# A change to a kernel

A Trainium2 kernel in raw Bass. Each change is traced through the code before it is run; then its result is given, and at the end why.

## The inputs

The reference program's inputs, by name, type and shape:

~~~text
L0_attn_x: float32 [8, 512, 128]
L0_attn_ln1_w: float32 [128]
L0_attn_Wq: float32 [128, 128]
L0_attn_Wk: float32 [128, 128]
L0_attn_Wv: float32 [128, 128]
L0_attn_rel_bias: float32 [32, 16]
L0_attn_scale: float32 [16]
L0_attn_Wo: float32 [128, 128]
L0_attn_ln2_w: float32 [128]
L0_attn_W1: float32 [128, 512]
L0_attn_W2: float32 [512, 128]
L0_ffn_router_w: float32 [8, 128]
L0_ffn_gate_w: float32 [8, 352, 128]
L0_ffn_up_w: float32 [8, 352, 128]
L0_ffn_down_w: float32 [8, 128, 352]
~~~

## The kernel

This version passes the check below. Parts that the changes do not touch are left out, as marked.

~~~python
from contextlib import ExitStack
import numpy as np
import concourse.bass as bass
from concourse import mybir
ALU = mybir.AluOpType
ACT = mybir.ActivationFunctionType
AX = mybir.AxisListType.X
F32 = mybir.dt.float32
BF16 = mybir.dt.bfloat16
I32 = mybir.dt.int32
P = 128
NEG = -1.0e30
RING = 16
INNER = 8
ROWS = 72
UNITS = 5
GROUPS = 4
NU = UNITS * GROUPS
# ... lines 19 to 22 left out
PE_AT = (dict(val=1, turn0=4, turn1=8, xt=-5, qk0=-4, qk1=-2, rx=3, logits=4, vsum=1, o0=3, o1=3, yt=5, wo=6, zt=7, h0=8, h1=9, h2=10, h3=10, ffn_a=12, ffn=13, count=6, peel00=5, peel01=6, peel10=9, peel11=10),
    dict(rx=0, logits=1, vsum=0, count=3, o0=1, o1=2, yt=3, wo=5, zt=6, h0=7, h1=7, h2=7, h3=7, ffn_a=8, ffn=8))
ACT_AT = (dict(val=2, seed=1, xt=-6, qk0=-5, qk1=-2, out0=12, out1=1, rx=2, rexp=6, yt=4, ysq=12, zt=7, h0=8, h1=9, h2=10, h3=10, xb2=3, part0=4, half0=4, last0=6, part1=8, half1=9, last1=10, xar=-7, xa=1),
    dict(out1=0, rx=0, xb2=2, rexp=3, yt=4, zt=6, ysq=6, h0=6, h1=6, h2=7, h3=7, xa=3))
# ... lines 27 to 34 stand in the diff
PADS_AT = 32
STEPS = 16
M1_USES = ("rx", "logits", "vsum", "o0", "o1", "yt", "wo", "zt", "h0", "h1", "h2", "h3", "ffn", "count")
ROUTE_USES = ("rx", "logits", "count")
# ... lines 39 to 45 left out
def block_kernel(nc, x_d, ln1_d, wq_d, wk_d, wv_d, rel_d, scale_d, wo_d, ln2_d, w1_d, w2_d,
                 router_d, gate_d, up_d, down_d, out_d):
    NB, S, D = x_d.shape
    BUCKETS, H = rel_d.shape
    DH = D // H
    HID = w1_d.shape[1]
    E, I, _ = gate_d.shape
    T = S // P
    NT = NB * T
    NTOK = NB * S
    HC = HID // P
    IC = [(c * P, min(P, I - c * P)) for c in range((I + P - 1) // P)]
    REGION = NTOK + P
    DUMMY = E * REGION
    STILES = (2 * NTOK + E * (P - 1)) // P
    ROW = D + 2
    WEXP = 2 * I + len(IC) * P
# ... lines 63 to 74 left out
    with ExitStack() as ctx:
        def sb(name, shape, dt=F32):
            return ctx.enter_context(nc.sbuf_tensor(name, shape, dt))
        def sem(name):
            return ctx.enter_context(nc.semaphore(name))
        X = sb("X", [P, NT, D])
        XA = sb("XA", [P, T, D])
        WALL0 = 22528
        arena = sb("arena", [P, WALL0 + E * WEXP])
        KS = arena[:, 0:4096].bitcast(BF16).rearrange("p (h t) -> p h t", h=H)
        QS = arena[:, 4096:8192].bitcast(BF16).rearrange("p (h t) -> p h t", h=H)
# ... lines 86 to 90 left out
        QK = arena[:, WALL0 + 4608:WALL0 + 5632].rearrange("p (t c) -> p t c", t=T)
# ... lines 92 to 94 left out
        WALL = arena[:, WALL0:WALL0 + E * WEXP]
# ... lines 96 to 103 left out
        IDN = sb("IDN", [P, P])
# ... lines 105 to 126 left out
        STP = sb("STP", [P, 2, T, 6])
        MVP = sb("MVP", [P, 2, T, 2])
        SSY = sb("SSY", [P, T])
        RZ = sb("RZ", [P, 4, T])
# ... lines 131 to 135 left out
        XBA = sb("XBA", [P, 2, T, 2, ROW])
        XB = [XBA[:, r] for r in range(2)]
        XBT = sb("XBT", [P, S])
        R = 2 * T
# ... lines 140 to 144 left out
        MX = sb("MX", [P, 4, R])
        EX = sb("EX", [P, R, E + 1])
# ... lines 147 to 161 left out
        BR, CMR, RB = yw[0:H, 0:3 * P], yw[0:H, 3 * P:4 * P], ynw[0:H, 0:BUCKETS]
# ... lines 163 to 166 left out
        FLIP = h1w[:, 4 * TW:4 * TW + P]
# ... lines 168 to 171 left out
        XGA = sb("XGA", [P, INNER * ROW])
        YSA = sb("YSA", [P, INNER * D])
        XGB = arena[:, 8192:8192 + (RING - INNER) * ROW]
        YSB = arena[:, 8192 + (RING - INNER) * ROW:8192 + (RING - INNER) * (ROW + D)]
        XG = [a[:, ROW * r:ROW * (r + 1)] for a, n in ((XGA, INNER), (XGB, RING - INNER)) for r in range(n)]
        YS = [a[:, D * r:D * (r + 1)] for a, n in ((YSA, INNER), (YSB, RING - INNER)) for r in range(n)]
# ... lines 178 to 180 left out
        PADV = [a[:, 0:E * ROW].rearrange("p (e c) -> p e c", c=ROW) for a in (XGA, WSX)]
        NIC = len(IC)
        CHUNKS = [(P, 0, P * (NIC - 1)), (IC[-1][1], P * (NIC - 1), P * NIC)]
        WSEL = [arena[:, 2 * I * r:2 * I * (r + 1)] for r in range(4)]
# ... lines 185 to 192 stand in the diff
        M1S = [ctx.enter_context(nc.psum_tensor(f"M1{r}", [P, 512], F32)) for r in range(2)]
        x_in = [sem(f"x_in{i}") for i in range(4)]
        w_in = sem("w_in")
# ... lines 196 to 246 left out
        route_w = sem("route_w")
        idx_rdy = sem("idx_rdy")
        dest_rdy = sem("dest_rdy")
        scattered = [sem("scattered0"), sem("scattered1")]
# ... lines 251 to 253 left out
        table_rdy = sem("table_rdy")
        stg_in = [sem(f"stg_in{i}") for i in range(NST)]
        wt_full, wt_free = sem("wt_full"), sem("wt_free")
# ... lines 257 to 264 stand in the diff
        f_stat, f_rstd, f_ln = sem("f_stat"), sem("f_rstd"), sem("f_ln")
        f_out = [sem("f_out0"), sem("f_out1")]
        f_seed, f_sum, f_bn = sem("f_seed"), sem("f_sum"), sem("f_bn")
        f_dve_rstd, f_dve_ln = sem("f_dve_rstd"), sem("f_dve_ln")
        out_done = [sem("out_done0"), sem("out_done1")]
        assert EARLY * P <= 2 * (NTOK - 2 * S) - E * (P - 1)
        assert FIRST * P <= 2 * (NTOK - 4 * S) - E * (P - 1)
# ... lines 272 to 279 left out
        TAB_BANKS = [SC[:, k // 2, 512 * (k % 2):512 * (k % 2 + 1)] for k in range(4)] + [M1S[k % 2][:, :] for k in range(TABS - 4)]
# ... lines 281 to 301 left out
        def drained(body, k):
            return free1(body, k), use1(body, k) // 2 + 1
# ... lines 304 to 308 left out
        FY = [arena[:, 1024 * r:1024 * (r + 1)].rearrange("p (k t d) -> p k t d", k=2, t=T) for r in range(NB)]
        SUMS = [SC[:, 0, 0:512], SC[:, 0, 512:1024], SC[:, 1, 0:512], SC[:, 1, 512:1024], M0[:, :], OA[:, :], M1S[0][:, :], M1S[1][:, :]]
# ... lines 311 to 344 left out
        def copy_lot(copy, i):
# ... lines 346 to 352 left out
            for k, c0, n, at in todo:
                ins = copy(WALL[0:k, at:at + n], M0[0:k, c0:c0 + n])
            ins.then_inc(wt_free, 1)
# ... lines 356 to 367 left out
        def store(sp, b):
            if b in OUT_POOL:
                sp.wait_ge(f_out[1], OUT_POOL.index(b) + 1)
            else:
                sp.wait_ge(f_out[0], OUT_VECTOR.index(b) + 1)
            sp.dma_start(out_v[:, T * b:T * (b + 1), :], X[:, T * b:T * (b + 1), :]).then_inc(out_done[b % 2], 16)
# ... lines 374 to 377 left out
            return 16 * b + 4 * g + more, 12 * b + 3 * g - more
        def lots_at(b, n):
            u = NU * b + n
# ... lines 381 to 386 stand in the diff
            return range(NU if b < NB else STEPS if b == NB else EARLY - STEPS)
        def weights_offset(eng, s):
            return eng.value_load(SRI[0:1, 1, s:s + 1], min_val=0, max_val=(E - 1) * WEXP)
        @block.sync
        def _(sp):
            def load_x(i):
                sp.dma_start(X[:, HX * i:HX * (i + 1), :], x_v[:, HX * i:HX * (i + 1), :]).then_inc(x_in[i], 16)
            load_x(0)
            with nc.allow_non_contiguous_dma(reason="small vectors"):
                sp.dma_start(LNW[:, 0:1], ln1_d.rearrange("(h a) -> h a", a=1)).then_inc(w_in, 16)
                sp.dma_start(LNW[:, 1:2], ln2_d.rearrange("(h a) -> h a", a=1)).then_inc(w_in, 16)
                for n, w in enumerate((wq_d, wk_d, wv_d)):
                    sp.dma_start(WRAW[:, n * D:(n + 1) * D], w).then_inc(w_in, 16)
                sp.dma_start(RB[:, :], rel_d.rearrange("r h -> h r")).then_inc(rel_in, 16)
                sp.dma_start(SCP[:, :], scale_d.rearrange("(h a) -> h a", a=1)).then_inc(rel_in, 16)
                sp.dma_start(NWB[:, 0:H], bass.AP(scale_d.tensor, scale_d.offset, [[0, P], [1, H]])).then_inc(rel_in, 16)
# ... lines 403 to 507 left out
        def _(pe):
# ... lines 509 to 518 left out
            def keep_busy(n, bank=M1S[1]):
                for _ in range(n):
                    pe.matmul(bank[:, 0:2 * P], IDN[:, :], IDN[:, :].unsqueeze(1).broadcast_to([P, 2, P]), start=True, stop=True)
# ... lines 522 to 631 left out
            def ffn(body, tiles):
                take1(body, "ffn")
                M1 = bank1(body, "ffn")
                pe.wait_ge(*drained(body, "h3"))
                for t in tiles:
                    for c in range(HC):
                        mm = pe.matmul(M1[:, P * t:P * (t + 1)], H1T[:, c, P * t:P * (t + 1)], W2[:, c, :],
                                       start=c == 0, stop=c == HC - 1)
                return mm
            def on_m1(body, k):
                b = body - 2 if k in ROUTE_USES else body - 1
                take1(body, k)
                M1 = bank1(body, k)
                if k in ("o0", "o1"):
                    pe.wait_ge(o_out, 2 * b + 2)
                    for i in range(2):
                        t = 2 * int(k[1]) + i
                        for bank in range(2):
                            mm = pe.transpose(M1[:, 256 * i + P * bank:256 * i + P * (bank + 1)],
                                              OS[:, bank, P * t:P * (t + 1)], IDN[:, :])
                elif k == "vsum":
                    mm = pe.matmul(M1[0:1, 0:P], XSUM[:, b:b + 1], WQKV[:, 2 * D:3 * D], start=True, stop=True)
                elif k == "yt":
                    pe.wait_ge(yn_rdy, b + 1)
                    mm = turn4(M1, YN)
                elif k == "wo":
                    pe.wait_ge(*drained(body, "yt"))
                    if b == 0:
                        pe.wait_ge(w2_in, 16 * N_W2)
                    for t in range(T):
                        mm = pe.matmul(M1[:, P * t:P * (t + 1)], YT[:, P * t:P * (t + 1)], WO[:, :], start=True, stop=True)
                elif k == "zt":
                    pe.wait_ge(*drained(body, "wo"))
                    mm = turn4(M1, Y)
                elif k in ("h0", "h1", "h2", "h3"):
                    c = int(k[1])
                    pe.wait_ge(*drained(body, "zt"))
                    if b == 0 and c == 0:
                        pe.wait_ge(wq_rdy, 2)
                    mm = pe.matmul(M1[:, :], W1[:, P * c:P * (c + 1)], ZT[:, :], start=True, stop=True)
                elif k == "ffn":
                    mm = ffn(body, range(T // 2, T))
# ... lines 674 to 680 stand in the diff
                        mm = pe.matmul(M1[:, E * t:E * (t + 1)], XBT[:, P * t:P * (t + 1)], RT[:, :], start=True, stop=True)
                else:
                    pe.wait_ge(route_m, b // 2 + 1)
                    pe.matmul(M1[:, 0:R * E], TRI[:, :], MM[:, :, :].rearrange("p t e -> p (t e)"), start=True, stop=False,
                              skip_group_check=True)
                    for t in range(R):
                        mm = pe.matmul(M1[:, E * (t + 1):E * (R + 1)], ONES[:, :],
                                       MM[:, t, :].unsqueeze(1).broadcast_to([P, R - t, E]), start=False, stop=t == R - 1,
                                       skip_group_check=True)
                mm.then_inc(full1(body, k)[0], 1)
            def weights(i):
# ... lines 692 to 694 left out
                    pe.wait_ge(wt_free, i)
                pe.wait_ge(stg_in[i % NST], 16 * (i // NST + 1))
                for j, (kind, a, c) in enumerate(lots[i]):
# ... lines 698 to 746 stand in the diff
            keep_busy(2, OA)
            for i in range(2):
                pre_qk(0, i)
                keep_busy(2, OA)
            pre_val(0)
            keep_busy(9, OA)
# ... lines 753 to 779 left out
            PRE = PE_AT[0]
            for b in range(NB + 2):
                at = PE_AT[b >= NB]
                for n in positions(b):
# ... lines 784 to 810 left out
                    if 2 <= due(PRE["xt"], b, n) < NB:
                        pre_xt(due(PRE["xt"], b, n))
                    for i in range(2):
                        if 2 <= due(PRE[f"qk{i}"], b, n) < NB:
                            pre_qk(due(PRE[f"qk{i}"], b, n), i)
# ... lines 816 to 820 left out
                    for i in lots_at(b, n):
                        weights(i)
                    for s in early_tile(b, n):
# ... lines 824 to 832 stand in the diff
                    mm = pe.matmul(SUMS[b], IDN[:, :], FY[b][:, k, :, :].rearrange("p t d -> p (t d)"), start=k == 0, stop=k == 1)
                mm.then_inc(sum_full, 1)
        @block.scalar
        def _(act):
            def exp_unit(b, n):
                u = n % UNITS
                act.wait_ge(qk_done, NU * b + n + 1)
# ... lines 840 to 842 left out
                act.activation(EB[u], SC[:, n % 2, :], ACT.Exp).then_inc(exp_done, 1)
            def pre_copy(b, k):
                act.wait_ge(m0_full, USES0 * b + k + 1)
                if k == 0:
                    act.activation(XART[:, :], M0[:, :], ACT.Copy, accum_out=XSUM[:, b:b + 1]).then_inc(m0_free, 1)
                    return
                if k < 3:
# ... lines 850 to 853 left out
                    act.activation(SQ[:, ts, :], M0[:, :], ACT.Square).then_inc(m0_free, 1)
# ... lines 855 to 877 left out
            def norm(dst, b, r):
                for t in range(T):
                    i = T * b + t
                    ins = act.activation(dst[:, t, :], X[:, i, :], ACT.Identity, bias=NM0[:, r, i:i + 1], scale=RSR[:, r, i:i + 1])
# ... lines 882 to 887 left out
            def xa(b):
                if b > 0:
                    act.wait_ge(*drained(b, "wo"))
                norm(XA, b, 0).then_inc(xa_rdy, 1)
            def first_part(b, m):
# ... lines 893 to 895 left out
                act.activation(PP[:, m, 0, :], M0[:, :], ACT.Copy).then_inc(part1_rdy, 1)
            def second_part(b, m):
                act.wait_ge(rest_full, 4 * b + 2 * m + 1)
                act.activation(PP[:, m, 1, :], M0[:, :], ACT.Copy).then_inc(part2_rdy, 1)
            def third_part(b, m):
                act.wait_ge(rest_full, 4 * b + 2 * m + 2)
                act.activation(PP[:, m, 2, :], M0[:, :], ACT.Copy).then_inc(m0_free, 1)
            def out_bank(b, bank):
# ... lines 904 to 906 left out
                act.activation(OS[:, bank, :], OA[:, :], ACT.Copy).then_inc(o_out, 1)
            def evac(body, k):
                act.wait_ge(*full1(body, k))
# ... lines 910 to 933 stand in the diff
            PRE = ACT_AT[0]
            act.preload_act_table_set("natural_log_exp_and_others")
# ... lines 936 to 941 left out
            act.activation(CF[:, :], OA[:, 0:H], ACT.Exp).then_inc(cf_rdy, 1)
# ... lines 943 to 957 left out
            for b in range(NB + 2):
                at = ACT_AT[b >= NB]
                for n in positions(b):
                    for i in lots_at(*divmod(NU * b + n - 1, NU)):
# ... lines 962 to 965 left out
                                act.wait_ge(parts_out[m], 16 * NB)
                        copy_lot(act.copy, i)
# ... lines 968 to 975 stand in the diff
                        root_seeds(due(PRE["seed"], b, n))
                    if 1 <= due(PRE["val"], b, n) < NB:
                        pre_copy(due(PRE["val"], b, n), 3)
                    for m in range(2):
                        if 1 <= due(PRE[f"part{m}"], b, n) < NB:
                            first_part(due(PRE[f"part{m}"], b, n), m)
                        if 1 <= due(PRE[f"half{m}"], b, n) < NB:
                            second_part(due(PRE[f"half{m}"], b, n), m)
                        if 1 <= due(PRE[f"last{m}"], b, n) < NB:
                            third_part(due(PRE[f"last{m}"], b, n), m)
                    if 2 <= due(PRE["xar"], b, n) < NB:
                        xar(due(PRE["xar"], b, n))
                    for k, name in enumerate(("xt", "qk0", "qk1")):
# ... lines 989 to 998 left out
                    if n == at["ysq"] and 1 <= b <= NB:
                        act.wait_ge(*drained(b, "wo"))
                        if b >= 2:
                            act.wait_ge(yroot_rdy, b - 1)
                        for t in range(T):
                            ins = act.activation(A[:, t, :], Y[:, t, :], ACT.Square, accum_out=SSY[:, t:t + 1])
                        ins.then_inc(ssy_rdy, 1)
                    for k in uses(b):
                        if k in at and n == at[k]:
# ... lines 1008 to 1023 stand in the diff
                act.wait_ge(f_stat, 2 * q + 2)
                act.activation(y, MV[:, 2 * T * q:2 * T * (q + 1), 1], ACT.Ln, bias=FEPS[:, 0:1]).then_inc(f_seed, 1)
                act.wait_ge(f_seed, 2 * q + 1)
                act.activation(y, y, ACT.Exp, scale=-0.5).then_inc(f_seed, 1)
            def final_norm(b):
                rooted(act, b)
                for t in range(T):
                    i = T * b + t
                    ins = act.activation(FY[b][:, 0, t, :], summed(b, t), ACT.Identity, bias=NM0[:, 0, i:i + 1],
                                         scale=RSR[:, 0, i:i + 1])
                ins.then_inc(f_ln, 1)
# ... lines 1035 to 1045 left out
        def _(dve):
            steps = [0]
            def link(ins):
                steps[0] += 1
                ins.then_inc(dve_step, 1)
# ... lines 1051 to 1053 left out
            def x_moments(i0, i1):
                for i in range(i0, i1):
                    last = dve.bn_stats(ST[:, i, :], X[:, i, :])
                link(last)
                for i in range(i0, i1):
                    last = dve.bn_aggr(MV[:, i, :], ST[:, i, :])
# ... lines 1060 to 1133 left out
            def post(body, k):
# ... lines 1135 to 1155 left out
                elif k == "ffn":
                    dve.wait_ge(yroot_rdy, b + 1)
                    for t in range(T):
                        last = dve.scalar_tensor_tensor(A[:, t, :], M1[:, P * t:P * (t + 1)], RZ[:, 0, t:t + 1], Y[:, t, :],
# ... lines 1160 to 1162 left out
            def stats(src, r, done):
                for t in range(T):
                    last = dve.bn_stats(STP[:, r, t, :], src[:, t, :])
                link(last)
                for t in range(T):
                    last = dve.bn_aggr(MVP[:, r, t, :], STP[:, r, t, :])
                last.then_inc(done, 1)
            def take_logits(b):
                dve.wait_ge(*full1(b + 2, "logits"))
                dve.tensor_copy(LG[:, T * (b % 2):T * (b % 2 + 1), :].rearrange("p t e -> p (t e)"), bank1(b + 2, "logits")[:, 0:T * E]
                                ).then_inc(free1(b + 2, "logits"), 1)
            def top(b, k):
                if k == 0:
                    dve.wait_ge(*drained(b + 2, "logits"))
                lg = (LG, LG2)[k]
                link(dve.tensor_reduce(MX[:, k, :], lg[:, :, :], AX, ALU.max))
                link(dve.tensor_tensor(EQ[:, :, :], lg[:, :, :], bc(MX[:, k, :], [P, R, E]), ALU.is_equal))
                link(dve.tensor_tensor(EQ[:, :, :], EQ[:, :, :], REV[:, :, :], ALU.mult))
                link(dve.tensor_reduce(MX[:, 2, :], EQ[:, :, :], AX, ALU.max))
                link(dve.tensor_tensor(OH[:, k], EQ[:, :, :], bc(MX[:, 2, :], [P, R, E]), ALU.is_equal))
                if k == 0:
                    link(dve.scalar_tensor_tensor(LG2[:, :, :], OH[:, 0], NEG, LG[:, :, :], ALU.mult, ALU.add))
            def second_best(b):
                top(b, 1)
                dve.tensor_tensor(MM[:, :, :], OH[:, 0], OH[:, 1], ALU.add).then_inc(route_m, 1)
                dve.tensor_tensor(EX[:, :, 0:E], LG[:, :, :], bc(MX[:, 0, :], [P, R, E]), ALU.subtract)
                dve.tensor_tensor(EX[:, :, E], MX[:, 1, :], MX[:, 0, :], ALU.subtract).then_inc(route_d, 1)
            def shares(b):
                q = b // 2
# ... lines 1192 to 1200 stand in the diff
                M1 = bank1(b + 2, "count")
                link(dve.tensor_tensor(POS[:, :, :], M1[:, 0:R * E].rearrange("p (t e) -> p t e", t=R),
                                       TB[:, :].unsqueeze(1).broadcast_to([P, R, E]), ALU.add))
                dve.tensor_tensor(TB[:, :], TB[:, :], M1[:, R * E:(R + 1) * E], ALU.add).then_inc(free1(b + 2, "count"), 1)
                link(dve.tensor_tensor(PSEL[:, :, :, :], OH[:, :, :, :], POS[:, :, :].unsqueeze(1).broadcast_to([P, 2, R, E]), ALU.mult))
                dve.wait_ge(*drained(b + 2, "count"))
                link(dve.tensor_reduce(POSF[:, :, :], PSEL[:, :, :, :], AX, ALU.add))
                if q >= 2:
                    for r in range(2):
                        dve.wait_ge(scattered[r], 16 * 2 * T * (q - 1))
# ... lines 1211 to 1237 left out
                dve.tensor_scalar(SRI[:, 1, s0:s0 + n], exp, float(E - 1), float(WEXP), ALU.min, ALU.mult).then_inc(table_rdy, 1)
            def used_tiles(n):
                link(dve.tensor_scalar(NTF[:, 1, :], NTF[:, 1, :], float(n), None, ALU.min))
# ... lines 1241 to 1261 stand in the diff
            x_moments(HX, 2 * HX)
            norm_sums(0)
            norm_roots(0)
# ... lines 1265 to 1270 left out
            def ones_at_first(half):
                dve.wait_ge(tab_exp, TABS // 2 * (half + 1))
                dve.memset(TAB[0:1, H // 2 * half:H // 2 * (half + 1), 0:1], 1.0).then_inc(tab_rdy, 1)
                dve.wait_ge(tab_rdy, half + 1)
# ... lines 1275 to 1279 left out
            PRE = DVE_AT[0]
            if PRE["norm0"] < 0:
                norm_sums(1)
            for b in range(NB + 2):
                at = DVE_AT[b >= NB]
                for n in positions(b):
                    if b == 0 and n == TABLE_AT[-1] + 2:
                        ones_at_first(1)
                    if b < NB and (n % UNITS in (0, 2, 4) or n % UNITS == 1 and takes(b, n // UNITS)):
                        dve.wait_ge(exp_done, NU * b + n + 1)
                        mul(b, n)
                    if b == NB - 1 and n == NU - 2:
                        dve.wait_ge(qk_done, NU * NB)
                        dve.wait_ge(wt_free, NWT)
                        dve.wait_ge(table_rdy, 1)
                        select(0)
# ... lines 1296 to 1302 stand in the diff
                        norm_roots(due(PRE["norm1"], b, n))
                    if 1 <= due(PRE["norm2"], b, n) < NB:
                        norm_apply(due(PRE["norm2"], b, n))
# ... lines 1306 to 1334 left out
                    if 1 <= b <= NB:
# ... lines 1336 to 1343 left out
                        if n == at["ln"]:
                            dve.wait_ge(a_rstd, c + 1)
                            for t in range(T):
                                last = dve.tensor_scalar(A[:, t, :], A[:, t, :], MVP[:, 0, t, 0:1], RZ[:, 1, t:t + 1],
                                                         ALU.subtract, ALU.mult)
                            link(last)
                        if n == at["xstat"] + (b == NB - 1):
                            x1 = X[:, T * c:T * (c + 1), :]
                            link(dve.tensor_tensor(x1, x1, A[:, :, :], ALU.add))
# ... lines 1353 to 1369 stand in the diff
                else:
                    dve.wait_ge(f_sum, BY_POOL.index(b) + 1)
                for t in range(T):
                    last = dve.bn_stats(ST[:, T * b + t, :], summed(b, t))
                last.then_inc(f_bn, 1)
            def moments(b):
                dve.wait_ge(f_bn, b + 1)
                for t in range(T):
                    last = dve.bn_aggr(MV[:, T * b + t, :], ST[:, T * b + t, :])
                last.then_inc(f_stat, 1)
# ... lines 1380 to 1389 left out
            def norm(b):
                rooted(dve, b)
                for t in range(T):
                    i = T * b + t
                    last = dve.tensor_scalar(FY[b][:, 0, t, :], summed(b, t), MV[:, i, 0:1], RSR[:, 0, i:i + 1],
# ... lines 1395 to 1428 left out
        def _(pool):
# ... lines 1430 to 1442 left out
            pool.affine_select(out=IDN[:, :], in_=IDN[:, :], compare_op=ALU.not_equal, fill=1.0, base=0,
                               pattern=[[-1, P]], channel_multiplier=1)
            pool.affine_select(out=TRI[:, :], in_=TRI[:, :], compare_op=ALU.is_gt, fill=0.0, base=0,
                               pattern=[[1, P]], channel_multiplier=-1)
            link(pool.memset(NIB[:, :], 0.0))
            pool.affine_select(out=NIB[:, :], in_=NIB[:, :], compare_op=ALU.not_equal, fill=-1.0, base=0,
                               pattern=[[-1, P]], channel_multiplier=1).then_inc(nib_rdy, 1)
# ... lines 1450 to 1465 left out
            def far_values(b):
# ... lines 1467 to 1471 left out
                for t in range(2):
                    last = pool.tensor_tensor(V2F[b % 2][:, t, :].rearrange("p (h s) -> p h s", h=H),
                                              V2[b % 2][:, t, :].rearrange("p (h s) -> p h s", h=H),
                                              CF[:, :].unsqueeze(2).broadcast_to([P, H, 32]), ALU.mult)
                last.then_inc(v2f_rdy, 1)
# ... lines 1477 to 1497 stand in the diff
                pause()
                pool.wait_ge(ys_rdy, s + 1)
                pool.indirect_dma_start(out=ytok_d.ap(),
                                        out_offset=bass.IndirectOffsetOnAxis(ap=XG[r][:, D + 1:D + 2].bitcast(I32), axis=0),
                                        in_=YS[r], in_offset=None).then_inc(ys_out[r], 16)
            far_values(0)
            pool.wait_ge(tab_rdy, 1)
            PRE = POOL_AT[0]
            for b in range(NB + 2):
                at = POOL_AT[b >= NB]
                for n in positions(b):
                    g, u = divmod(n, UNITS)
                    if b < NB and (u == 3 or u == 1 and not takes(b, g)):
                        pool.wait_ge(exp_done, NU * b + n + 1)
# ... lines 1512 to 1518 left out
                    if 1 <= due(PRE["far"], b, n) < NB:
                        far_values(due(PRE["far"], b, n))
                    if 1 <= b <= NB:
                        c = b - 1
                        if n == at["yroot"]:
                            pool.wait_ge(ssy_rdy, c + 1)
                            inv_root(0, SSY[:, :], 1.0 / D, RMS_EPS, yroot_rdy)
                        if n == at["aroot"]:
                            pool.wait_ge(a_stat, c + 1)
                            inv_root(1, MVP[:, 0, :, 1], 1.0, LN_EPS, a_rstd)
                        if n == at["xroot"]:
# ... lines 1530 to 1543 stand in the diff
                pool.tensor_tensor(FY[b][:, 0], FY[b][:, 0], FY[b][:, 1], ALU.add).then_inc(f_sum, 1)
            def residual(b):
                if b in NORM_VECTOR:
                    pool.wait_ge(f_dve_ln, NORM_VECTOR.index(b) + 1)
                else:
                    pool.wait_ge(f_ln, NORM_SCALAR.index(b) + 1)
                x1 = X[:, T * b:T * (b + 1), :]
# ... lines 1551 to 1589 left out
~~~

## The check

Each version is built for the chip and then run in the instruction-level simulator with its race detector on. The run must end, and the outputs must be finite and agree with the reference within bounds. A version can fail by a data race, a semaphore race, a deadlock, NaN or inf, wrong values, a read of memory that it has not written, or a refusal by the build. The simulator fills memory that was never written with NaN and refuses most reads of bytes that still belong to an earlier tile.

## Change 1, to the kernel above

~~~diff
--- before.py
+++ after.py
@@ -27,8 +27,11 @@
 DVE_AT = (dict(norm0=-3, norm1=1, norm2=1, lg=2, top2=3, top2b=3, vsum=0, o0=1, o1=1, wo=4, ffn=13, astat=13, place=5, place2=6, tab0=6, tab1=6, tab2=9, ln=16, xstat=16, xb=19),
     dict(lg=1, top2=1, top2b=2, vsum=0, place=3, place2=3, tab0=4, tab1=17, tab2=21, o0=1, o1=2, wo=5, ffn=8, astat=9, ln=12, xstat=13, xb=15))
 POOL_AT = (dict(far=9, yroot=11, aroot=14, xroot=19, sc0=5, sc1=10, sc2=13, sc3=17, sc4=22, sc5=22, sc6=23, sc7=23),
-    dict(yroot=6, aroot=9, xroot=13, sc0=3, sc1=4, sc2=4, sc3=5, sc4=5, sc5=6, sc6=7, sc7=8))
+    dict(yroot=6, aroot=9, xroot=13))
 WEIGHTS_AT = (14, 3)
+LATE5_AT = (2, 4, 6, 8, 10, 12, 14, 15)
+LATE67_AT = 3
+DOUBLE = 24
 FIRST = 24
 EARLY = 40
 TABLE_AT = (0, 1, 2, 3, 6, 7)
@@ -185,8 +188,9 @@
         MOE0 = 4 * 2 * I
         XGT = [arena[:, MOE0 + P * r:MOE0 + P * (r + 1)] for r in range(2)]
         SGB = [arena[:, MOE0 + 2 * P + NIC * P * r:MOE0 + 2 * P + NIC * P * (r + 1)] for r in range(2)]
-        HTB = [arena[:, MOE0 + 2 * P + NIC * P * (2 + r):MOE0 + 2 * P + NIC * P * (3 + r)] for r in range(2)]
-        assert MOE0 + 2 * P + 4 * NIC * P <= 8192
+        HTB = [arena[:, MOE0 + 2 * P + NIC * P * (2 + r):MOE0 + 2 * P + NIC * P * (3 + r)] for r in range(3)]
+        assert MOE0 + 2 * P + 5 * NIC * P <= 8192
+        XBL = arena[:, 17408:17408 + 2 * T * ROW].rearrange("p (t k c) -> p t k c", t=T, k=2)
         SC = ctx.enter_context(nc.psum_tensor("SC", [P, 2, 1024], F32))
         OA = ctx.enter_context(nc.psum_tensor("OA", [P, 512], F32))
         M0 = ctx.enter_context(nc.psum_tensor("M0", [P, 512], F32))
@@ -257,8 +261,8 @@
         xg_in = [sem(f"xg_in{i}") for i in range(RING)]
         xt_full, xt_rdy = sem("xt_full"), sem("xt_rdy")
         wsel_rdy = sem("wsel_rdy")
-        gate_full, up_full, sg_rdy, h_rdy = sem("gate_full"), sem("up_full"), sem("sg_rdy"), sem("h_rdy")
-        y_full, ys_rdy = sem("y_full"), sem("ys_rdy")
+        tile_full, sg_rdy, h_rdy = sem("tile_full"), sem("sg_rdy"), sem("h_rdy")
+        ys_rdy = sem("ys_rdy")
         ys_out = [sem(f"ys_out{i}") for i in range(RING)]
         yt_in = [sem(f"yt_in{b}") for b in range(NB)]
         sum_full = sem("sum_full")
@@ -381,6 +385,14 @@
             first, second = NU * (NB - 2) + WEIGHTS_AT[0], NU * (NB - 1) + WEIGHTS_AT[1]
             i = u - first if u < first + NHI else u - second + NHI if u >= second else -1
             return [i] if 0 <= i < NWT else []
+        def xb(b):
+            return XBL if b == NB - 1 else XB[b % 2]
+        def turned(s):
+            return (M1S[0] if s >= DOUBLE and s % 2 else M0)[:, 0:P]
+        def result(s):
+            return (M1S[1] if s >= DOUBLE and s % 2 else OA)[:, 0:P]
+        def had_bank(s):
+            return s - 1 if s <= DOUBLE else s - 2 if s > DOUBLE + 1 else -1
         def early_tile(b, n):
             return [n + STEPS * (b - NB)] if b >= NB else []
         def positions(b):
@@ -674,7 +686,7 @@
                 elif k == "rx":
                     pe.wait_ge(xb_rdy, b + 1)
                     for t in range(T):
-                        mm = pe.transpose(M1[:, P * t:P * (t + 1)], XB[b % 2][:, t, 0, 0:D], IDN[:, :])
+                        mm = pe.transpose(M1[:, P * t:P * (t + 1)], xb(b)[:, t, 0, 0:D], IDN[:, :])
                 elif k == "logits":
                     pe.wait_ge(*drained(body, "rx"))
                     for t in range(T):
@@ -698,49 +710,60 @@
                     i0, k = IC[c] if kind == "d" else (P * j, P)
                     mm = pe.transpose(M0[0:k, P * j:P * (j + 1)], WST[i % NST][:, i0:i0 + k], IDN[:, :])
                 mm.then_inc(wt_full, 1)
-            def xt(s, r, nload):
-                pe.wait_ge(xg_in[r % RING], nload)
-                pe.wait_ge(xt_rdy, s)
-                pe.transpose(M0[:, 0:P], XG[r % RING][:, 0:D], IDN[:, :]).then_inc(xt_full, 1)
-            def gu(s, r):
-                pe.wait_ge(wsel_rdy, s + 1)
-                if s + 1 == STILES:
+            def xt(s):
+                r, it = s % RING, s // RING
+                pe.wait_ge(xg_in[r], 16 * (it + 1))
+                if had_bank(s) >= 0:
+                    pe.wait_ge(xt_rdy, had_bank(s) + 1)
+                elif s > 0:
+                    pe.wait_ge(*drained(NB + 1, "logits"))
+                    pe.wait_ge(*drained(NB + 1, "count"))
+                return pe.transpose(turned(s), XG[r][:, 0:D], IDN[:, :])
+            def half(s, m, chunks):
+                for c in chunks:
+                    i0, n = IC[c]
+                    mm = pe.matmul(SC[0:n, s % 2, 512 * m + P * c:512 * m + P * (c + 1)], WSEL[s % 4][:, I * m + i0:I * m + i0 + n],
+                                   XGT[s % 2], start=True, stop=True)
+                return mm
+            def down(s):
+                off = weights_offset(pe, s)
+                pe.wait_ge(h_rdy, s + 1)
+                if had_bank(s) >= 0:
+                    pe.wait_ge(ys_rdy, had_bank(s) + 1)
+                for c, (i0, n) in enumerate(IC):
+                    mm = pe.matmul(result(s), HTB[s % 3][0:n, P * c:P * (c + 1)],
+                                   WALL[0:n, bass.ds(off + 2 * I + P * c, P)], start=c == 0, stop=c == NIC - 1)
+                return mm
+            def step(s):
+                if s < STILES:
+                    pe.wait_ge(wsel_rdy, s + 1)
                     pe.wait_ge(xt_rdy, s + 1)
-                for m in range(2):
-                    for c, (i0, n) in enumerate(IC):
-                        mm = pe.matmul(SC[0:n, r % 2, 512 * m + P * c:512 * m + P * (c + 1)], WSEL[s % 4][:, I * m + i0:I * m + i0 + n],
-                                       XGT[r % 2], start=True, stop=True)
-                    mm.then_inc((gate_full, up_full)[m], 1)
-            def down(s, r, off):
-                pe.wait_ge(h_rdy, s + 1)
-                if s >= 1:
-                    pe.wait_ge(ys_rdy, s)
-                for c, (i0, n) in enumerate(IC):
-                    mm = pe.matmul(OA[:, 0:P], HTB[r % 2][0:n, P * c:P * (c + 1)],
-                                   WALL[0:n, bass.ds(off + 2 * I + P * c, P)], start=c == 0, stop=c == NIC - 1)
-                mm.then_inc(y_full, 1)
-            def woff(s):
-                return weights_offset(pe, s)
-            def step(s, r, it):
-                if s + 1 < STILES:
-                    xt(s + 1, r + 1, 16 * (it + 1 + (r + 1) // RING))
+                    if s >= 2:
+                        pe.wait_ge(sg_rdy, s - 1)
+                    half(s, 0, range(NIC))
+                    if s + 2 < STILES:
+                        xt(s + 2)
+                    if s >= 2:
+                        pe.wait_ge(h_rdy, s - 1)
+                    mm = half(s, 1, range(NIC - 1))
+                if s >= 2:
+                    mm = down(s - 2)
                 if s < STILES:
-                    gu(s, r)
-                if s >= 1:
-                    down(s - 1, r + 1, woff(s - 1))
+                    mm = half(s, 1, (NIC - 1,))
+                mm.then_inc(tile_full, 1)
             def early(s):
                 if s == 0:
                     pe.wait_ge(table_rdy, 1)
                     pe.wait_ge(exp_done, NU * NB)
                     pe.wait_ge(wt_free, NWT)
-                    pe.wait_ge(xg_in[0], 16)
-                    pe.transpose(M0[:, 0:P], XG[0][:, 0:D], IDN[:, :]).then_inc(xt_full, 1)
+                    xt(0).then_inc(xt_full, 1)
                     keep_busy(8, SC[:, 1, :])
-                if s == 1:
+                    xt(1).then_inc(xt_full, 1)
+                if s == 2:
                     pe.wait_ge(o_out, 2 * NB)
                 if s == FIRST:
                     pe.wait_ge(table_rdy, 2)
-                step(s, s % RING, s // RING)
+                step(s)
             pe.wait_ge(const_rdy, 1)
             keep_busy(9, OA)
             pre_xt(0)
@@ -824,9 +847,9 @@
                         if s > 0:
                             early(s)
             pe.wait_ge(table_rdy, 3)
-            for s in range(EARLY, STILES + 1):
-                step(s, s % RING, s // RING)
-            keep_busy(29)
+            for s in range(EARLY, STILES + 2):
+                step(s)
+            keep_busy(29, SC[:, 0, :])
             for b in BY_TENSOR:
                 pe.wait_ge(yt_in[b], 16)
                 for k in range(2):
@@ -910,24 +933,23 @@
                 dst, func = {"yt": (YT[:, :], ACT.Copy), "zt": (ZT[:, :], ACT.Copy),
                              "rx": (XBT[:, :], ACT.Copy)}.get(k) or (H1T[:, int(k[1]), :], ACT.Relu)
                 act.activation(dst, bank1(body, k)[:, :], func).then_inc(free1(body, k), 1)
-            def evac_x(s, r):
-                act.wait_ge(xt_full, s + 1)
-                act.activation(XGT[r % 2], M0[:, 0:P], ACT.Copy).then_inc(xt_rdy, 1)
-            def silu(s, r):
-                act.wait_ge(gate_full, s + 1)
+            def evac_x(s):
+                act.activation(XGT[s % 2], turned(s), ACT.Copy).then_inc(xt_rdy, 1)
+            def silu(s):
                 for k, c0, c1 in CHUNKS:
-                    ins = act.activation(SGB[r % 2][0:k, c0:c1], SC[0:k, r % 2, c0:c1], ACT.Silu)
+                    ins = act.activation(SGB[s % 2][0:k, c0:c1], SC[0:k, s % 2, c0:c1], ACT.Silu)
                 ins.then_inc(sg_rdy, 1)
-            def evac_y(s, r):
-                act.wait_ge(y_full, s + 1)
-                act.activation(YS[r % RING], OA[:, 0:P], ACT.Copy, scale=XG[r % RING][:, D:D + 1]).then_inc(ys_rdy, 1)
-            def step(s, r):
-                if s + 1 < STILES:
-                    evac_x(s + 1, r + 1)
+            def evac_y(s):
+                r = s % RING
+                act.activation(YS[r], result(s), ACT.Copy, scale=XG[r][:, D:D + 1]).then_inc(ys_rdy, 1)
+            def step(s):
+                act.wait_ge(tile_full, s + 1)
+                if s + 2 < STILES:
+                    evac_x(s + 2)
+                if s >= 2:
+                    evac_y(s - 2)
                 if s < STILES:
-                    silu(s, r)
-                if s >= 1:
-                    evac_y(s - 1, r - 1)
+                    silu(s)
             def exp_table(k):
                 act.wait_ge(tab_full, k + 1)
                 act.activation(TABF[:, 512 * k:512 * (k + 1)], TAB_BANKS[k], ACT.Exp).then_inc(tab_exp, 1)
@@ -968,8 +990,10 @@
                     if b < NB:
                         exp_unit(b, n)
                     if b == NB and n == 0:
-                        evac_x(0, 0)
-                        step(0, 0)
+                        for s in range(2):
+                            act.wait_ge(xt_full, s + 1)
+                            evac_x(s)
+                        step(0)
                     if b == 0 and n in TABLE_AT:
                         exp_table(TABS // 2 + TABLE_AT.index(n))
                     if 1 <= due(PRE["seed"], b, n) < NB:
@@ -1008,16 +1032,16 @@
                             evac(b, k)
                     if b >= 2 and n == at["xb2"]:
                         act.wait_ge(xb_rdy, b - 1)
-                        x2 = XB[b % 2]
+                        x2 = xb(b - 2)
                         act.activation(x2[:, :, 1, 0:D], x2[:, :, 0, 0:D], ACT.Copy).then_inc(xb2_rdy, 1)
                     if b % 2 and b >= 3 and n == at["rexp"]:
                         act.wait_ge(route_d, (b - 1) // 2)
                         act.activation(EX[:, :, :], EX[:, :, :], ACT.Exp).then_inc(route_e, 1)
                     for s in early_tile(b, n):
                         if s > 0:
-                            step(s, s % RING)
-            for s in range(EARLY, STILES + 1):
-                step(s, s % RING)
+                            step(s)
+            for s in range(EARLY, STILES + 2):
+                step(s)
             act.preload_act_table_set("natural_log_exp_and_others")
             def final_seeds(q):
                 y = RSR[:, 0, 2 * T * q:2 * T * (q + 1)]
@@ -1192,9 +1216,15 @@
                 dve.wait_ge(route_e, q + 1)
                 link(dve.tensor_reduce(MX[:, 2, :], EX[:, :, 0:E], AX, ALU.add))
                 link(dve.reciprocal(MX[:, 3, :], MX[:, 2, :]))
-                w = MX[:, 3, :].rearrange("p (r t) -> p r t", r=2)
-                dve.tensor_copy(XBA[:, :, :, 0, D], w)
-                dve.tensor_tensor(XBA[:, :, :, 1, D], w, EX[:, :, E].rearrange("p (r t) -> p r t", r=2), ALU.mult).then_inc(route_w, 1)
+                w, e = MX[:, 3, :].rearrange("p (r t) -> p r t", r=2), EX[:, :, E].rearrange("p (r t) -> p r t", r=2)
+                if 2 * q + 2 < NB:
+                    dve.tensor_copy(XBA[:, :, :, 0, D], w)
+                    dve.tensor_tensor(XBA[:, :, :, 1, D], w, e, ALU.mult).then_inc(route_w, 1)
+                else:
+                    for r in range(2):
+                        dve.tensor_copy(xb(2 * q + r)[:, :, 0, D], w[:, r])
+                        ins = dve.tensor_tensor(xb(2 * q + r)[:, :, 1, D], w[:, r], e[:, r], ALU.mult)
+                    ins.then_inc(route_w, 1)
             def place(b):
                 q = b // 2
                 dve.wait_ge(*full1(b + 2, "count"))
@@ -1241,21 +1271,20 @@
                 dve.tensor_tensor(AE[:, 0:1], AE[:, 0:1], NTF[:, 1, 0:1], ALU.add)
                 link(dve.tensor_tensor(NTF[:, 0, 1:E], NTF[:, 1, 1:E], NTF[:, 1, 0:E - 1], ALU.subtract))
                 link(dve.tensor_tensor(AE[:, 1:E], AE[:, 1:E], NTF[:, 0, 1:E], ALU.add))
-            def hidden(s, r):
+            def hidden(s):
                 dve.wait_ge(sg_rdy, s + 1)
-                dve.wait_ge(up_full, s + 1)
                 for k, c0, c1 in CHUNKS:
-                    ins = dve.tensor_tensor(HTB[r % 2][0:k, c0:c1], SGB[r % 2][0:k, c0:c1], SC[0:k, r % 2, 512 + c0:512 + c1],
+                    ins = dve.tensor_tensor(HTB[s % 3][0:k, c0:c1], SGB[s % 2][0:k, c0:c1], SC[0:k, s % 2, 512 + c0:512 + c1],
                                             ALU.mult)
                 ins.then_inc(h_rdy, 1)
             def select(s):
                 if s in (FIRST, EARLY):
                     dve.wait_ge(table_rdy, 2 if s == FIRST else 3)
                 dve.tensor_copy(WSEL[s % 4], WALL[:, bass.ds(weights_offset(dve, s), 2 * I)]).then_inc(wsel_rdy, 1)
-            def step(s, r):
+            def step(s):
                 if s + 2 < STILES:
                     select(s + 2)
-                hidden(s, r)
+                hidden(s)
             dve.memset(AE[:, :], 0.0)
             x_moments(T, HX)
             dve.wait_ge(x_in[1], 16)
@@ -1296,7 +1325,7 @@
                     if b == NB - 1 and n == NU - 1:
                         select(1)
                     if b == NB and n == 0:
-                        step(0, 0)
+                        step(0)
                     if 1 <= due(PRE["norm0"], b, n) < NB:
                         norm_sums(due(PRE["norm0"], b, n))
                     if 1 <= due(PRE["norm1"], b, n) < NB:
@@ -1353,17 +1382,17 @@
                             stats(x1, 1, x1_stat)
                         if n == at["xb"]:
                             dve.wait_ge(x1_rstd, c + 1)
-                            if c >= 2:
+                            if 2 <= c < NB - 1:
                                 dve.wait_ge(scattered[c % 2], 16 * 2 * T * (c // 2))
                             for t in range(T):
-                                last = dve.tensor_scalar(XB[c % 2][:, t, 0, 0:D], X[:, T * c + t, :], MVP[:, 1, t, 0:1],
+                                last = dve.tensor_scalar(xb(c)[:, t, 0, 0:D], X[:, T * c + t, :], MVP[:, 1, t, 0:1],
                                                          RZ[:, 2, t:t + 1], ALU.subtract, ALU.mult)
                             last.then_inc(xb_rdy, 1)
                     for s in early_tile(b, n):
                         if s > 0:
-                            step(s, s % RING)
+                            step(s)
             for s in range(EARLY, STILES):
-                step(s, s % RING)
+                step(s)
             def stats_of(b):
                 if b in BY_TENSOR:
                     dve.wait_ge(sum_full, BY_TENSOR.index(b) + 1)
@@ -1477,21 +1506,23 @@
             def inv_root(k, src, scale, eps, done):
                 link(pool.tensor_scalar(RZ[:, k, :], src, scale, eps, ALU.mult, ALU.add))
                 pool.tensor_tensor(RZ[:, k, :], RZ[:, k, :], MH[:, 0:T], ALU.pow).then_inc(done, 1)
-            def scatter(b, t):
+            def scatter(b, t, choices=(0, 1)):
                 r = b % 2
-                if t == 0:
+                if t == 0 and 0 in choices:
+                    if b == NB - 1:
+                        pool.wait_ge(scattered[r], 16 * 2 * T * (b // 2))
                     pool.wait_ge(xb2_rdy, b + 1)
                     pool.wait_ge(xb_rdy, b + 1)
-                    pool.iota(XB[r][:, :, :, D + 1].bitcast(I32), pattern=[[1, T], [T, 2]], base=2 * S * b,
+                    pool.iota(xb(b)[:, :, :, D + 1].bitcast(I32), pattern=[[1, T], [T, 2]], base=2 * S * b,
                               channel_multiplier=2 * T).then_inc(dest_rdy, 1)
                     pool.wait_ge(dest_rdy, b + 1)
                     pool.wait_ge(idx_rdy, b // 2 + 1)
                     pool.wait_ge(route_w, b // 2 + 1)
-                for k in range(2):
+                for k in choices:
                     if b >= NB - 4:
                         pause()
                     pool.indirect_dma_start(out=slots_d.ap(), out_offset=bass.IndirectOffsetOnAxis(ap=IDX[b // 2 % 2][:, k, T * r + t:T * r + t + 1], axis=0),
-                                            in_=XB[r][:, t, k, :], in_offset=None).then_inc(scattered[r], 16)
+                                            in_=xb(b)[:, t, k, :], in_offset=None).then_inc(scattered[r], 16)
             def pause():
                 link(pool.memset(IDLE[:, :], 0.0))
             def put(s, r):
@@ -1530,14 +1561,19 @@
                             pool.wait_ge(x1_stat, c + 1)
                             inv_root(2, MVP[:, 1, :, 1], 1.0, LN_EPS, x1_rstd)
                     for body in (b - 1, b):
-                        if body % 2 and body >= 3:
+                        if body % 2 and 3 <= body < NB:
                             for k in range(2 * T):
-                                if n + NU * (b - body) == POOL_AT[body >= NB][f"sc{k}"]:
+                                if (b < NB or k < T) and n + NU * (b - body) == PRE[f"sc{k}"]:
                                     scatter(body - 3 + k // T, k % T)
+                    if b == NB and n in LATE5_AT:
+                        scatter(NB - 3, LATE5_AT.index(n) // 2, (LATE5_AT.index(n) % 2,))
+                    if b == NB + 1 and n == LATE67_AT:
+                        for k in range(2 * T):
+                            scatter(NB - 2 + k // T, k % T)
                     for s in early_tile(b, n):
-                        if s >= 1:
-                            put(s - 1, (s - 1) % RING)
-            for s in range(EARLY - 1, STILES):
+                        if s >= 2:
+                            put(s - 2, (s - 2) % RING)
+            for s in range(EARLY - 2, STILES):
                 put(s, s % RING)
             def add_pair(b):
                 pool.wait_ge(yt_in[b], 16)
~~~

### Trace

1. Diff, in order.
- Constants: POOL_AT[1] loses sc0..sc7. LATE5_AT, LATE67_AT and DOUBLE=24 are new.
- HTB gets three slots. XBL is a new arena view at 17408..17408+2T·ROW.
- Semaphores gate_full, up_full and y_full merge into tile_full.
- Helpers xb, turned, result and had_bank are new. M1S[0] and M1S[1] serve odd tiles from 24.
- PE: `rx` reads xb(b). xt runs two tiles ahead and down two behind. The last loop runs to STILES+1, and the final keep_busy uses SC[:,0,:].
- ACT: one tile_full wait per step, then evac_x(s+2), evac_y(s-2), silu(s). `xb2` uses xb(b-2).
- DVE: weights go to xb for the last pair. hidden uses HTB[s%3] without up_full. The xb wait excludes c=NB-1.
- Pool: scatter takes choices, there are new scatter positions, and put runs two behind.

2. Start-up. early(0): xt(0) goes to M0, xt_full=1. xt(1) also uses M0; had_bank(1)=0, so it waits xt_rdy>=1. ACT waits xt_full 1, runs evac_x(0), then waits xt_full 2 and runs evac_x(1). PE step(0) needs xt_rdy 1, and xt(2) needs xt_rdy 2. Both are supplied before ACT blocks on tile_full 1. The keep_busy into SC[:,1,:] follows `exp_done, NU * NB`. No cycle here.

3. Middle trip, s=10. PE waits wsel_rdy 11, xt_rdy 11 and sg_rdy 9 (silu(8) has left the gate bank of SC[0]). After half 0, xt(12) waits xt_rdy 12, which is evac_x(11) in ACT step 9. Then h_rdy 9 (hidden(8) has left the up bank). down(8) waits ys_rdy 8, evac_y(7), again ACT step 9. ACT step 9 needs tile_full 10 only. So PE step s depends on ACT s-1, on hidden s-2 and on select(s) from DVE step s-2; the ring is acyclic.

4. Does tile_full cover every matmul? It sits on the last matmul of the step. The Trainium skill's TensorE page says matmuls complete in program order, so the mid-step transpose and down are finished too. That also replaces up_full for DVE: hidden waits sg_rdy s+1, and silu(s) followed tile_full s+1.

5. Buffer reuse.
- XGT[s%2]: evac_x(s+2) follows tile_full s+1, the end of tile s's reads.
- SGB[s%2]: silu(s) follows PE step s, which waited h_rdy s-1, so hidden(s-2) is done.
- HTB[s%3]: hidden(s) follows PE step s; the former reader down(s-3) ran in step s-1.
- WSEL[(s+2)%4]: tile s-2's reads ended before hidden(s-1) could run, earlier on DVE.
- With NIC<=4 (512-column banks), I<=512: 4096+256+2560=6912<=8192, so the assert holds. HTB[2] lies in old Q/K bytes, and select(0) already follows qk_done NU·NB.

6. Bank split. s=24: M0, predecessor 23. s=25: had_bank=-1, M1S[0]; s=26 gives 24 and s=27 gives 25, matching parity. xt(25) runs in step 23, at b=NB+1, n=7, and waits logits and count drained. The banks alternate over rx, logits, count, and logits itself waits rx drained, so both M1 banks are empty. result(25) has no wait of its own, but it follows xt(25) on PE, so M1S[1] is covered. Any keep_busy in the omitted loop lines cannot be seen. Logits (n=1) and count (n=3) precede n=7, so no deadlock.

7. OA: down(0) now runs in step 2, and the wait `o_out, 2 * NB` moved to s==2. Steps 0 and 1 touch no OA. This closes.

8. Tail. Steps STILES and STILES+1 take mm from down alone, so it is defined; ACT runs the same range and evac_y reaches STILES-1. The last down waited h_rdy STILES, so keep_busy on SC[:,0,:] races with neither silu nor hidden. M1S[1] would have met a pending evac_y; it is no longer written there.

9. Ring. xt(s+2) needs the load into slot (s+2)%16, whose old tile s-14 was stored after ACT step s-12. Sixteen slots suffice. The load count 16*(s//16+1) matches one DMA per visit. SP's lines are left out; the YS reuse wait is presumably carried there as well.

10. Table look-ahead. Step 22 needs tile 24, whose blocks 4 and 5 are scattered by body NB, n=15 (step 15). Step 38 (n=22) needs tile 40: blocks 6 and 7 are scattered at n=3, and DVE tab2 at 21 precedes its step 37. PE waits table_rdy 2 at s=24 while down(24) comes in step 26. It waits table_rdy 3 before step 40, and down(40) comes in step 42.

11. Scatter coverage with NB=8. Body 7 yields block 4 at n=5,10,13,17. Its k>=T hits at b=8 are excluded, and LATE5_AT gives t=0..3, k=0,1: eight scatters, with the iota only at the first. Body 9 is excluded; LATE67 issues blocks 6 and 7 once each. For bodies 3 and 5 the positions 22 and 23 fall in b<NB and survive. PRE supplies those keys, so no missing POOL_AT[1] key is read.

12. The removed wait: DVE xb(7) no longer waits scattered[1]. Could block 7 overwrite block 5's rows in flight? It writes XBL, and the last weights go to xb(6) and xb(7), leaving XB[1] alone. Could the counts mix? Pool waits scattered[1]>=384 before block 7; blocks 1,3,5 give exactly 3·128. Block 6 still has DVE's c=6 wait of 384. IDX[1], rewritten at q=3, belonged to blocks 2 and 3, and `place` waits 256; block 5 uses IDX[0].

13. XBL contents: columns 0..D-1 for k=0 from DVE, k=1 from ACT `xb(b - 2)` at b=9, D from shares, D+1 from iota. All 130 are written before the scatter through xb_rdy 8, xb2_rdy 8, route_w 4 and dest_rdy 8. Its columns 17408..18448 miss XGB/YSB (8192..10256 if D=128) and WALL (22528 on). Other arena tenants are left out. The write at b=NB, n=15 follows block 7's attention chain and `wt_free, NWT`, so attention buffers and weight staging would be dead.

14. Pool blocking: put(s-2) waits ys_rdy s-1, from ACT step s. Roots at 6, 9, 13 come before the put of their position, and DVE needs them at 8, 12, 15. At n=3 the scatters wait on DVE and ACT work that needs only earlier puts. No cycle.

15. Weighing: no printed fault. The riskiest access is XBL over unseen arena tenants, closed by the block 7 dependency chain and the DVE wait `wt_free, NWT`. Next comes M1S reuse at tile 25, closed by the two drained waits. The forecast is a pass.

Verdict before the run: it passes the check (chance of passing: 86 in 100).

### Result

The version passed the check. It also gave the right result on a Trainium2 chip.

## Why change 1 passed

A near version failed with a semaphore race:

~~~text
SemaphoreRace: Pool (I-12741) increments semaphore 168:scattered1 from 384 to 400 and is not ordered after SP (I-648)'s wait for it >= 384, which can be met by Pool (I-12611) (incremented it to 336), Pool (I-12628) (incremented it to 352), Pool (I-12649) (incremented it to 368), Pool (I-12660) (incremented it to 384) and also by Pool (I-12628) (incremented it to 352), Pool (I-12649) (incremented it to 368), Pool (I-12660) (incremented it to 384) and this update: on hardware the wait may pass after either.
~~~

From that version to this one:

~~~diff
--- before.py
+++ after.py
@@ -1510,4 +1510,6 @@
                 r = b % 2
                 if t == 0 and 0 in choices:
+                    if b == NB - 1:
+                        pool.wait_ge(scattered[r], 16 * 2 * T * (b // 2))
                     pool.wait_ge(xb2_rdy, b + 1)
                     pool.wait_ge(xb_rdy, b + 1)
~~~

The change most easily breaks at the count on `scattered[1]`. Blocks 1, 3 and 5 make 24 scatters of 16, so 384. Block 7 now fills `XBL`, and the DVE wait became `if 2 <= c < NB - 1:`. Before the change, DVE waited for 384 before block 7's `xb_rdy`, and Pool waits `xb_rdy` before it scatters block 7. That indirect order is gone for c = 7.

The near version had nothing in its place. Its message says that Pool I-12741, raising the semaphore from 384 to 400, is not ordered after SP I-648's wait for 384. That wait can be met without I-12611's increment, by I-12628, I-12649, I-12660 and this update. SP could then go on while one of block 5's scatters has not landed. SP's lines are left out; likely they fetch tiles from the scattered slots.

This version adds `pool.wait_ge(scattered[r], 16 * 2 * T * (b // 2))`, which is 16·2·4·3 = 384. It stands before any scatter of block 7, so only the earlier 24 can make up SP's 384.

The message states the rule: an increment that is not ordered after a wait must not be able to help meet it in place of one that the wait counts. The Trainium skill's DMA page gives the ground: their queue does not order a later DMA's write after an earlier DMA's write, and two in flight on one semaphore can fill each other's count.

The trace in hindsight. The forecast was right. Step 12 decided it: it asked whether the counts could mix, and closed that with Pool's wait for 384 and blocks 1, 3, 5 giving exactly 3·128, which recounts to 384. It did not name the SP wait that the line protects.



Step 6 rested on an unseen alternation of the M1 banks and on omitted `keep_busy` calls, step 9 on a presumed SP wait for YS reuse, and step 13 on unseen arena tenants. The pass in the simulator settles these for its race detector and bounds; on the chip only the right result is known. Step 15 named `XBL` as the riskiest access, while the near version broke on the semaphore.

To carry over. When a buffer split removes a wait on a DMA semaphore, check whether that wait also kept later DMAs from adding to a count that another engine still awaits. If it did, the next DMA on the same semaphore must be ordered after that full count, as here by a wait on the issuing engine, or after the other engine's wait.
